# A change to a kernel

A Trainium2 kernel in raw Bass. Each change is traced through the code before it is run; then its result is given, and at the end why.

## The inputs

The reference program's inputs, by name, type and shape:

~~~text
x: float32 [6250, 256]
src: int32 [100000]
dst: int32 [100000]
L0_gnn_W1: float32 [6, 256, 256]
L0_gnn_b1: float32 [6, 256]
L0_gnn_g1: float32 [6, 256]
L0_gnn_be1: float32 [6, 256]
L0_gnn_W2: float32 [6, 256, 256]
L0_gnn_b2: float32 [6, 256]
L0_gnn_g2: float32 [6, 256]
L0_gnn_be2: float32 [6, 256]
L0_mix_kln_weight: float32 [8, 1, 32]
L0_mix_kln_bias: float32 [8, 1, 32]
L0_mix_vln_weight: float32 [8, 1, 32]
L0_mix_vln_bias: float32 [8, 1, 32]
L0_ffn_Wr: float32 [256, 8]
L0_ffn_br: float32 [8]
L0_ffn_W1: float32 [8, 256, 256]
L0_ffn_b1: float32 [8, 256]
L0_ffn_g1: float32 [8, 256]
L0_ffn_be1: float32 [8, 256]
L0_ffn_m1: float32 [8, 256]
L0_ffn_v1: float32 [8, 256]
L0_ffn_W2: float32 [8, 256, 256]
L0_ffn_b2: float32 [8, 256]
L0_ffn_g2: float32 [8, 256]
L0_ffn_be2: float32 [8, 256]
L0_ffn_m2: float32 [8, 256]
L0_ffn_v2: float32 [8, 256]
L0_ffn_Wo: float32 [8, 256, 256]
L0_ffn_bo: float32 [8, 256]
~~~

## The kernel

This version passes the check below. Parts that the changes do not touch are left out, as marked.

~~~python
from contextlib import ExitStack
import concourse.bass as bass
from concourse import mybir
ACT = mybir.ActivationFunctionType
ALU = mybir.AluOpType
AX = mybir.AxisListType
I16 = mybir.dt.int16
U16 = mybir.dt.uint16
BF16 = mybir.dt.bfloat16
FP8 = mybir.dt.float8e4
F32 = mybir.dt.float32
F32R = mybir.dt.float32r
I32 = mybir.dt.int32
N = 6250
C = 256
E = 100000
LAYERS = 6
HEADS = 8
EXPERTS = 8
NB = 49
LASTB = N - 128 * (NB - 1)
CH = 500
NCH = 13
HC = 250
NG = 4
GN = CH * NG
GW = 125
GJ = 17
NGW = GN // GW
NGU = NGW * GJ
NHC = (N - GN) // HC
NDC = (N - GN + CH - 1) // CH
NTB = 5
TILES = (NB + NTB - 1) // NTB
RING = 5
# ... lines 36 to 41 stand in the diff
NR = (NGU + 127) // 128
NWA = NWT + NR
CODES = NB * WIN
ROWS = 782
T8ROWS = E // 8 + 1 + 16 * GJ
PKLEN = 8 * (T8ROWS - 1) + 128
TAILR = (PKLEN - E) // 128
TAIL = 1750
NS_0, NS_G, NS_H = 6, 7, 3
FC = 512
NFC = 13
STEPS = NFC * EXPERTS
EC = 125
NEC = E // EC
class Lane:
    def __init__(self, sem):
        self.sem = sem
        self.n = 0
        self.code = []
        self.waited = {}
    def wait(self, *tokens):
        for t in tokens:
            if t is None:
                continue
            sem, value = t
            if self.waited.get(sem.name, 0) < value:
                self.waited[sem.name] = value
                self.code.append(lambda e, sem=sem, value=value: e.wait_ge(sem, value))
    def do(self, fn, *tokens):
        self.wait(*tokens)
# ... lines 72 to 75 left out
    def quiet(self, fn, *tokens):
        self.wait(*tokens)
        self.code.append(fn)
    def dma(self, slot, out, in_, *tokens):
        self.wait(*tokens)
# ... lines 81 to 84 left out
    def dma_words(self, slot, out, in_, *tokens):
        self.wait(*tokens)
# ... lines 87 to 90 left out
    def gather(self, slot, out, table, index, rows, *tokens):
        self.wait(*tokens)
# ... lines 93 to 98 left out
    def last(self):
        return (self.sem, self.n)
# ... lines 101 to 107 left out
def tt(q, out, a, b, op, *w):
    return q.do(lambda e: e.tensor_tensor(out, a, b, op=op), *w)
def tsc(q, out, a, s1, s2, op0, op1, *w):
    if op1 is None:
        return q.do(lambda e: e.tensor_scalar(out, a, s1, None, op0=op0), *w)
    return q.do(lambda e: e.tensor_scalar(out, a, s1, s2, op0=op0, op1=op1), *w)
# ... lines 114 to 125 left out
def add8(q, out, a, b, *w):
    return q.do(lambda e: e.tensor_tensor(out, a, b, op=ALU.add, saturate=False), *w)
def acopy8(q, out, a, *w):
    return q.do(lambda e: e.activation(out, a, ACT.Copy, saturate=False), *w)
# ... lines 130 to 133 left out
def mmd(q, out, lhsT, rhs, start, stop, *w):
    return q.do(lambda e: e.matmul(out, lhsT, rhs, start=start, stop=stop, skip_group_check=True), *w)
def tr(q, out, a, ident, *w):
    return q.do(lambda e: e.transpose(out, a, ident), *w)
def bcast(ap, axis, shape):
    return ap.unsqueeze(axis).to_broadcast(shape)
# ... lines 140 to 145 left out
def gnn_program(nc, x, src, dst, gW1, gb1, gg1, gbe1, gW2, gb2, gg2, gbe2,
# ... lines 147 to 155 left out
    pkd = dram("pkd", [PKLEN], I32)
# ... lines 157 to 159 left out
    ad = dram("ad", [NHC, 128, NB, HC], FP8)
# ... lines 161 to 165 left out
    PS = ctx.enter_context(nc.psum_tensor("PS", [128, 8, 512], F32))
    V, A, T, G, S = (Lane(sem(n)) for n in ("v_m", "a_m", "t_m", "g_m", "s_m"))
# ... lines 168 to 172 left out
    def landed(*names):
        return [(slots[k].sem, slots[k].n) for k in names if k in slots]
    def rows_of(b):
        return 128 if b < NB - 1 else LASTB
    ident = sb("ident", [128, 128], F32)
# ... lines 178 to 181 left out
    flag = sb("flag", [1, 1], I32)
    mid = ExitStack()
    gdst = sb("gdst", [128, NGU], F32, mid)
    gsrc = sb("gsrc", [128, NGU], I32, mid)
    iog = sb("iog", [128, GW], F32, mid)
    after = ExitStack()
# ... lines 188 to 190 left out
    scal = sb("scal", [128, 2, NWT * 128], BF16, mid)
# ... lines 192 to 210 left out
    prm = sb("prm", [120, C], F32, xs)
    diff = sb("diff", [128, 128], I32, xs)
    ii = sb("ii", [128, 256], I32, xs)
    ones = sb("ones", [128, 128], F32, xs)
    e1 = sb("e1", [128, NWA, 128], I32, xs)
    e2 = sb("e2", [128, NWA, 128], I32, xs)
    ti = sb("ti", [128, NWT, 128], I32, xs)
    blk = sb("blk", [128, NWT, 128], I32, xs)
# ... lines 219 to 226 left out
    iot2 = sb("iot2", [128, CODES, 2], BF16, win)
# ... lines 228 to 231 left out
    bad = sb("bad", [128, 4], F32, edg)
    mcol = sb("mcol", [128, 7], I32, edg)
    mcf = sb("mcf", [128, 7], F32, edg)
    thr = sb("thr", [128, NWA, 128], I16, edg)
    less = [sb(f"less{i}", [128, NWA, 128], BF16, edg) for i in range(2)]
# ... lines 237 to 239 left out
    w5i = sb("w5i", [128, NWA], I32, edg)
    cnt2 = sb("cnt2", [128, NWA], F32, edg)
    rowi = sb("rowi", [128, 2, NWA], I32, edg)
    rw = sb("rw", [128, 3, NR], I32, edg)
    gs = sb("gs", [128, NR, 128], F32, edg)
    lastr = sb("lastr", [128, 2, NR], F32, edg)
    off = sb("off", [128, NWA], F32, edg)
    dd = sb("dd", [128, NWA, 128], F32, edg)
    ok = sb("ok", [128, NWT, 128], F32, edg)
    code = sb("code", [128, NWT, 128], F32, edg)
    slo = sb("slo", [128, NWT, 128], F32, edg)
    key = sb("key", [128, NWT, 128], U16, edg)
    eq = [sb(f"eq{i}", [128, NWT, 128], BF16, edg) for i in range(3)]
    b23 = sb("b23", [128, 2 * NWT + NR], F32, edg)
    edg.close()
    U = sb("U", [128, RING, 500], F32R, win)
# ... lines 256 to 259 left out
    bst = sb("bst", [128, 2, N // HC, 6], F32, win)
# ... lines 261 to 265 left out
    A8 = [sb(f"A8{i}", [128, NB, HC], FP8, build) for i in range(2)]
    LB = [sb(f"LB{i}", [128, 2, 128, 2], BF16, build) for i in range(2)]
    RB = [sb(f"RB{i}", [128, 2, CODES, 2], BF16, build) for i in range(2)]
# ... lines 269 to 275 left out
    At = [sb(f"At{i}", [128, 2, NTB, HC], FP8, strm) for i in range(3)]
# ... lines 277 to 283 left out
    def mixer_memory(scope, tag):
# ... lines 285 to 288 left out
        return dict(
# ... lines 290 to 329 left out
    GP = {k: 6 * i for i, k in enumerate(("b1", "g1", "be1", "b2", "g2", "be2"))}
    FP = {k: 36 + 8 * i for i, k in enumerate(("b1", "g1", "be1", "m1", "v1", "b2", "g2", "be2", "m2", "v2"))}
# ... lines 332 to 350 left out
    thi = e1[:, :, :]
    t_thi = G.do(lambda e: e.iota(thi[:, 0:NWT, :], [[128 * WIN, NWT], [WIN, 128]], base=GN, channel_multiplier=0))
    t_thg = G.do(lambda e: e.iota(thi[:, NWT:NWA, :], [[128, NR], [1, 128]], base=0, channel_multiplier=0))
    t_w5i = G.do(lambda e: e.iota(w5i[:, 0:NWT], [[128 * WIN, NWT]], base=GN, channel_multiplier=WIN))
# ... lines 355 to 364 left out
    t_th = copy(V, thr[:, 0:NWT, :], thi[:, 0:NWT, :], t_thi)
    t = window_of(V, thi[:, NWT:NWA, :], t_thg)
    t_th = tsc(V, thr[:, NWT:NWA, :], thi[:, NWT:NWA, :], float(GW), None, ALU.mult, None, t)
    t_mcf = copy(V, mcf[:, :], mcol[:, :], t_mcol)
    t_less = [None, None]
    def count_rows(k):
        t = tsc(V, less[k % 2][:, :, :], thr[:, :, :], mcf[:, k:k + 1], None, ALU.is_gt, None, t_mcf, t_th, t_less[k % 2])
        for c in range(NWA):
            t_less[k % 2] = mmd(T, PS[:, 0, c:c + 1], less[k % 2][:, c, :], oneb[:, :], k == 0 and c == 0,
                                k == 6 and c == NWA - 1, t, t_oneb)
# ... lines 375 to 377 left out
    t_r1f = tsc(V, off[:, :], PS[:, 0, 0:NWA], 128.0, float(E - 128), ALU.mult, ALU.min, t_cnt1)
# ... lines 379 to 381 left out
    t_pkd = S.dma(slot("pkd"), pkd[0:E].rearrange("(p q) -> p q", q=800), srci[:, :], t_pk)
    t_pkd = S.dma(slot("pkd"), pkd[E:PKLEN].rearrange("(p q) -> p q", q=128), tail[:, :], t_tail)
# ... lines 384 to 386 left out
    t_w5 = tsc(V, w5i[:, NWT:NWA], rw[:, 1, :], float(GW), None, ALU.mult, None, t, t_w5i)
    t = stt(V, rw[:, 2, :], rw[:, 1, :], float(-GJ), rw[:, 0, :], ALU.mult, ALU.add, t)
    t_last = tsc(V, lastr[:, 0, :], rw[:, 2, :], float(GJ - 1), None, ALU.is_equal, None, t)
# ... lines 390 to 393 left out
    def norm_scale(g0, g1):
# ... lines 395 to 397 left out
        t_m = tt(V, st[:, b, 2], st[:, b, 2], st[:, b, 5], ALU.add, t)
        t_d2 = stt(V, tmp[:, b], tmp[:, b], 0.25, tmp[:, b], ALU.mult, ALU.mult, t_d)
        t_s = tt(V, st[:, b, 1], st[:, b, 1], st[:, b, 4], ALU.add, t_d)
        t = stt(V, va[:, b], st[:, b, 2], 1.0 / C, tmp[:, b], ALU.mult, ALU.add, t_m, t_d2)
# ... lines 402 to 410 left out
    def norm_scale_g(g0, g1):
# ... lines 412 to 414 left out
        t_m = tt(G, st[:, b, 2], st[:, b, 2], st[:, b, 5], ALU.add, t)
        t_d = tt(G, tmp[:, b], tmp[:, b], tmp[:, b], ALU.mult, t_d)
        t_m = tsc(G, st[:, b, 2], st[:, b, 2], 1.0 / C, 1e-5, ALU.mult, ALU.add, t_m)
        t_d = tsc(G, tmp[:, b], tmp[:, b], 0.25, None, ALU.mult, None, t_d)
        t = tt(G, va[:, b], st[:, b, 2], tmp[:, b], ALU.add, t_m, t_d)
# ... lines 420 to 440 left out
        e_ = min(2 * q + 2, NB)
# ... lines 442 to 451 left out
    t_ones = memset(G, ones[:, :], 1.0)
    t_id = tsc(G, ident[:, :], diff[:, :], 0.0, None, ALU.is_equal, None, t_diff)
    t_idb = copy(G, idb[:, :], ident[:, :], t_id)
    t_iog = copy(G, iog[:, :], ii[:, 0:GW], t_ii)
    for j in range(2):
        t_iot = copy(G, iot2[:, :, j], ii[:, 0:CODES], t_ii)
    for k in range(NWA):
        t_e1 = G.gather(slot("e1"), e1[:, k, :], dst.unsqueeze(1), rowi[:, 0, k:k + 1], E, t_r1, t_th)
    S.wait(t_e1)
    for g in range(5, NB // GB):
        fetch_x(g)
    for i, p in enumerate((gb1, gg1, gbe1, gb2, gg2, gbe2)):
        t_prm = S.dma(slot("prm"), prm[6 * i:6 * i + 6, :], p)
    for i, p in enumerate((fb1, fg1, fbe1, fm1, fv1, fb2, fg2, fbe2, fm2, fv2)):
        t_prm = S.dma(slot("prm"), prm[36 + 8 * i:44 + 8 * i, :], p)
    for i, p in enumerate((klw, klb, vlw, vlb)):
        t_prm = S.dma(slot("prm"), prm[116 + i:117 + i, :], p.rearrange("h o d -> o (h d)"))
# ... lines 469 to 478 left out
    t = tt(V, dd[:, :, :], e1[:, :, :], bcast(w5i[:, :], 2, [128, NWA, 128]), ALU.is_lt, t_e1, t_w5)
    t = red(V, cnt2[:, :], dd[:, :, :], ALU.add, t)
    t = tt(V, rowi[:, 1, :], off[:, :], cnt2[:, :], ALU.add, t, t_r1f)
    t_r2 = tt(V, rowi[:, 1, NWT:NWA], rowi[:, 1, NWT:NWA], rw[:, 2, :], ALU.add, t, t_rw)
    for k in range(NWA):
        t_e2 = G.gather(slot("e2"), e2[:, k, :], pkd.unsqueeze(1), rowi[:, 1, k:k + 1], PKLEN - 127, t_r2, t_pkd)
    t_gat = G.last()
# ... lines 486 to 488 left out
    t_bad = memset(V, bad[:, :], 0.0)
    t = tt(V, junk[0:125, 0:799], dsti[:, 1:800], dsti[:, 0:799], ALU.is_lt, t_dst)
    t_bad = tt(V, bad[0:124, 1:2], dnx[0:124, :], dsti[0:124, 799:800], ALU.is_lt, t_dnx, t_bad)
    for a in range(0, 799, 128):
        b = min(a + 128, 799)
        t_junk = mmd(T, PS[0:b - a, 0, 32:33], junk[0:125, a:b], oneb[0:125, :], a == 0, b == 799, t, t_oneb, t_r1f)
    for m in range(2):
        t = tr(T, PS[:, 1, 120 * m:120 * (m + 1)], prm[:, 128 * m:128 * (m + 1)], ident[0:120, 0:120], t_prm, t_id)
    t_pT = acopy(A, pT[:, :, :].rearrange("p a b -> p (a b)"), PS[:, 1, 0:240], t)
    for g in range(3, 4):
        norm_rows(g, A)
        norm_high(g)
    DD, E2 = dd[:, 0:NWT, :], e2[:, 0:NWT, :]
    t = tsc(V, e1[:, :, :], e2[:, :, :], 8191, None, ALU.bitwise_and, None, t_e2)
    t_dda = tt(V, dd[:, :, :], e1[:, :, :], bcast(w5i[:, :], 2, [128, NWA, 128]), ALU.subtract, t)
    t = tsc(V, ti[:, :, :], E2, 13, 127, ALU.logical_shift_right, ALU.bitwise_and, t_e2)
    t_slo = copy(V, slo[:, :, :], ti[:, :, :], t)
    t_blk = tsc(V, blk[:, :, :], E2, 20, None, ALU.logical_shift_right, None, t_e2)
    t_e2s = tsc(V, e2[:, :, :], e2[:, :, :], 13, None, ALU.logical_shift_right, None, t, t_blk)
    t_code = stt(V, code[:, :, :], DD, float(NB), blk[:, :, :], ALU.mult, ALU.add, t_dda, t_blk)
    t_gs = copy(V, gs[:, :, :], e2[:, NWT:NWA, :], t_e2s)
    for g in range(4, NB // GB):
        norm_rows(g, G)
    ev, turns = [None, None], [0]
    def turn_out(what, tw, to, n_):
        for a in range(0, n_, 256):
            j = turns[0]
            b = min(a + 256, n_)
            for k in range(a, b, 128):
                r = min(128, b - k)
                t = tr(T, PS[:, 2 + j % 2, k - a:k - a + r], what[0:r, k // 128, :], ident[0:r, 0:r], tw, t_id, ev[j % 2])
            ev[j % 2] = acopy(A, to[:, a:b], PS[:, 2 + j % 2, 0:b - a], t)
# ... lines 521 to 526 stand in the diff
    t = tsc(V, ok[:, :, :], DD, -1.0, 6.0, ALU.max, ALU.min, t_dda)
    t_key = stt(V, key[:, :, :], e2[:, 0:NWT, :], 8.0, ok[:, :, :], ALU.mult, ALU.add, t, t_e2s)
    t_eq = [None] * 3
    for j in range(1, 11):
        i = j % 3
        t = tt(V, eq[i][:, :, 0:128 - j], key[:, :, j:128], key[:, :, 0:128 - j], ALU.is_equal, t_key, t_eq[i])
        for bank, a, b in ((4, 0, 4), (5, 4, NWT)):
            t_eq[i] = mmd(T, PS[:, bank, 0:128 * (b - a)].rearrange("p (w q) -> p w q", q=128)[:, :, 0:128 - j], idb[:, :],
                          eq[i][:, a:b, 0:128 - j], j == 1, j == 10, t, t_idb)
# ... lines 536 to 541 stand in the diff
    t = tsc(V, b23[:, NWT:2 * NWT], b23[:, NWT:2 * NWT], 4.0, None, ALU.is_ge, None, t)
# ... lines 543 to 553 stand in the diff
    for q in range(EARLY // 2):
        first_h(q, G)
    t_low = G.last()
    put_rows(G, "xlo", 1, hlo, 0, EARLY, t_low)
    t_early = landed("xhi", "xlo")
    def keep_rows(S):
        slot("xnd").n = 0
        for a, b in ((0, 3), (3, 5), (5, 7)):
            rows_out(S, "xnd", xnd, XN, GB * a, GB * b, x_tok["xn", b - 1], x_tok["xn", a])
        return landed("xnd")
# ... lines 564 to 570 stand in the diff
        t1c, t1r, kbr = mem["t1c"], mem["t1r"], mem["kbr"]
        use = {}
        tok = {}
        def start():
            for i in range(2):
                tok["ones"] = memset(V, th[i][:, :, 128:129], 1.0, *ready)
        def sums_fetch(b):
            u, r = b % 2, rows_of(b)
            tok["x", b] = S.dma(slot(f"xq{tag}{u}"), xq[u][0:r, :], xnd[128 * b:128 * b + r, :], use.get(("x", u)), *ready)
        def sums_a(b):
            u, r = b % 2, rows_of(b)
            xh = xq[u][0:r, :].rearrange("p (h d) -> p h d", d=32)
            full = [r, HEADS, 32]
            m_, v_, s_, q_ = (hm[0:r, i, :] for i in range(4))
            t = red(V, m_, xh, ALU.add, tok["x", b], V.last())
            t = tsc(V, m_, m_, 1.0 / 32.0, None, ALU.mult, None, t)
            t = use["x", u] = tt(V, xc[0:r, :, :], xh, bcast(m_, 2, full), ALU.subtract, t)
            tok["sq"] = act(A, sq[0:r, :, :], xc[0:r, :, :], ACT.Square, 0.0, 1.0, t, tok.get("v"))
        def sums_v(b):
            u, r = b % 2, rows_of(b)
            m_, v_, s_, q_ = (hm[0:r, i, :] for i in range(4))
            t = tok["v"] = red(V, v_, sq[0:r, :, :], ALU.add, tok["sq"])
            t = tsc(V, v_, v_, 1.0 / 31.0, None, ALU.mult, None, t)
            t2 = tsc(V, s_, half[0:r, 0:HEADS], -1.0, None, ALU.mult, None, t)
            tok["root"] = tt(G, s_, v_, s_, ALU.pow, t2)
        def sums_c(b):
            u, r = b % 2, rows_of(b)
            v_, s_, q_ = (hm[0:r, i, :] for i in range(1, 4))
# ... lines 599 to 604 left out
        def sums_t(b):
            u, r = b % 2, rows_of(b)
            t, q_ = tok["q"], hm[0:r, 3, :]
            tok["t", b] = tt(V, th[u][0:r, :, 0:128].rearrange("p m (h d) -> p m h d", d=32),
                             xc[0:r, :, :].rearrange("p (m h) d -> p m h d", h=4),
                             bcast(q_.rearrange("p (m h) -> p m h", h=4), 3, [r, 2, 4, 32]), ALU.mult, t, use.get(("t", u)))
        def sums_b(b, start_, stop_):
            u, r = b % 2, rows_of(b)
            for m in range(2):
                use["t", u] = mmd(T, PS[:, bank, 129 * m:129 * m + 129], th[u][0:r, m, 0:128], th[u][0:r, m, 0:129],
                                  start_ and m == 0, stop_ and m == 1, tok["t", b], tok["ones"])
# ... lines 616 to 625 left out
        def products_fetch():
# ... lines 627 to 631 left out
            for i, p in enumerate((vlw, vlb)):
                S.dma(slot("mix" + tag), vwb[:, i, :, :].rearrange("p a b -> p (a b)"),
                      bcast(p.rearrange("h o d -> (h o d)"), 0, [128, C]), *w)
            tok["par"] = S.dma(slot("mix" + tag), kbr.rearrange("p a b -> p (a b)"), klb.rearrange("h o d -> o (h d)"))
        def products():
            vw, vb = vwb[:, 0, :, :], vwb[:, 1, :, :]
            for m in range(2):
                t_r = tr(T, PS[0:1, bank, 128 * m:128 * (m + 1)], t1c[:, m:m + 1], ident[:, :], tok["T2"])
            t = tt(V, t1r, PS[0:1, bank, 0:256].rearrange("p (m d) -> p m d", m=2), vw[0:1, :, :], ALU.mult, t_r, tok["par"])
            t = stt(V, t1r, vb[0:1, :, :], float(N), t1r, ALU.mult, ALU.add, t)
            for m in range(2):
                t_rk = mmd(T, PS[:, bank, 256 + 128 * m:256 + 128 * (m + 1)], kbr[:, m, :], t1r[:, m, :], True, True, t)
            for m in range(2):
# ... lines 645 to 649 left out
                tok["KV"] = tt(V, k_, k_, ident[:, :], ALU.add, t)
# ... lines 651 to 656 left out
        def out_fetch_p(b):
            u, r = b % 2, rows_of(b)
            tok["p", b] = S.dma(slot(f"xp{tag}{u}"), xp[u][0:r, :, :],
                                x[128 * b:128 * b + r, :].rearrange("p (m d) -> p m d", m=2), tok["KV"],
                                *landed(f"pd{tag}{u}"))
        def out_a(b):
            u, r = b % 2, rows_of(b)
            for m in range(2):
                t = tr(T, PS[:, bank, 128 * m:128 * m + r], xq[u][0:r, 128 * m:128 * (m + 1)], ident[0:r, 0:r],
# ... lines 666 to 670 left out
        def out_b(b):
            u, r = b % 2, rows_of(b)
            for m in range(2):
                t = mmd(T, PS[0:r, bank, 128 * m:128 * (m + 1)], xnT[u][:, m, 0:r], KV[:, m, :], True, True, tok["xnT", b],
# ... lines 675 to 679 left out
        return dict(start=start, sums_fetch=sums_fetch, sums_a=sums_a, sums_v=sums_v, sums_t=sums_t, sums_c=sums_c, sums_b=sums_b, keep=keep, products_fetch=products_fetch,
                    products=products, out_fetch_x=out_fetch_x, out_fetch_p=out_fetch_p, out_a=out_a, out_b=out_b)
    def expert_weights(V, A, S, st_, hi, lo, tag, *ready):
        use = [None, None]
        def piece(e_, j):
            w = (fW1, fW2, fWo)[j]
            t = S.dma(slot("fst" + tag), st_[:, :, :], w[e_].rearrange("(k p) m -> p k m", p=128), use[0], *ready)
            def split():
                t1 = acopy(A, hi[:, :, :], st_[:, :, :], t, use[1], *ready)
                t2 = use[0] = tt(V, lo[:, :, :], st_[:, :, :], hi[:, :, :].bitcast(F32), ALU.subtract, t1, use[1])
                S.dma(slot("fsw" + tag), whd[e_, j], hi[:, :, :].bitcast(F32), t1)
                use[1] = S.dma(slot("fsw" + tag), wld[e_, j], lo[:, :, :].bitcast(F32), t2)
            return split
        return piece
    def short_windows():
        V, A, T, G, S = (Lane(sem(n)) for n in ("v_w", "a_w", "t_w", "g_w", "s_w"))
        for q in (V, A, T, G, S):
            q.wait(*pro_end)
        w_use = [None]
        w_tok = [None]
        w_dma = [None]
        def fetch_weights(w):
            w_dma[0] = S.dma(slot("wst"), wst[:, :, :], w.rearrange("(k p) m -> p k m", p=128), w_tok[0])
        def split_weights():
            high_weights()
            low_weights()
        def high_weights():
            w_tok[0] = acopy(A, Wh[:, :, :], wst[:, :, :], w_dma[0], w_use[0])
        def low_weights():
            t = w_tok[0]
# ... lines 710 to 751 stand in the diff
        ring_n = [0]
        agg_free = [None, None]
        def cast(view, nb, n, eng, *tw):
            u = ring_n[0] % RING
            ring_n[0] += 1
            dst_ = U[:, u, 0:nb * n]
            if len(view.shape) == 4:
                dst_ = dst_.rearrange("p (b h d) -> p b h d", b=nb, d=HC)
            else:
                dst_ = dst_.rearrange("p (b d) -> p b d", b=nb)
            return u, (acopy if eng is A else copy)(eng, dst_, view, *tw, ring_free[u])
        def sums_at(ch):
            if ch["l"] == 0:
                return PS[:, ch["bank"], 0:2 * HC].rearrange("p (m n) -> p m n", m=2)[:, :, 0:ch["n"]]
            return PS[:, ch["bank"]:ch["bank"] + 2, 0:ch["n"]]
        def products(u, t, blocks, ch, first, last):
            n, to = ch["n"], sums_at(ch)
            for k, b in enumerate(blocks):
                rhs = U[:, u, k * n:(k + 1) * n]
                for m in range(2):
                    for i, h in enumerate((hhi, hlo)):
                        start_ = first and k == 0 and i == 0 and (m == 0 or ch["l"] > 0)
                        end_ = k == len(blocks) - 1 and i == 1
                        tok = (mmd if end_ and m == 1 else mm)(
                            T, to[:, m, :], h[:, b, 128 * m:128 * (m + 1)], rhs, start_,
                            last and end_, t, h_tok[b], agg_free[ch["i"] % 2])
            ring_free[u] = tok
            return tok
        def split3(to, m, xa, xb, n, halves, *w):
            for k in range(2):
                for j, (l_, r_) in enumerate(((Wh, xa), (Wl, xa), (Wh, xb))):
                    t = (mmd if k == 1 and j == 2 else mm)(
# ... lines 784 to 788 left out
        def mlp1_high(ch):
            n = ch["n"]
            ch["x"] = zsH, zsH[:, :, HC:2 * HC] if ch["l"] == 0 else zsL
            ch["in"] = ZT[:, :, ch["d0"]:ch["d0"] + n] if ch["bank"] is None else sums_at(ch)
# ... lines 793 to 801 left out
        def mlp1_out(ch, m):
            return PS[:, 4, HC * m:HC * m + ch["n"]] if ch["l"] == 0 else PS[:, 4 + m, 0:ch["n"]]
# ... lines 804 to 811 left out
        def mlp1_bias(ch):
            n, d0, b = ch["n"], ch["d0"], GP["b1"] + ch["l"]
            ch["z"] = [act(A, ZT[:, m, d0:d0 + n], mlp1_out(ch, m), ACT.Identity, pT[:, m, b:b + 1], 1.0, ch["z1"][m], ch["zs"],
                           *ch["tail"]) for m in range(2)]
            mlp_free[:] = ch["z"]
        def mlp1_stats(ch):
            n, d0 = ch["n"], ch["d0"]
            for m in range(2):
                ch["st"] = V.do(lambda e, m=m: e.bn_stats(bst[:, m, ch["i"], :], ZT[:, m, d0:d0 + n]), ch["z"][m])
        mlp1 = [mlp1_high, mlp1_low, mlp1_products, mlp1_bias, mlp1_stats]
        gat = {2: None, 5: None, 6: None}
        gat.update(mm=[None] * NS_H, bank=None, zt=None, self_=None, zw=None, turn=[None, None])
        def gather_layer(l, table, *ready):
# ... lines 825 to 832 left out
            def fetch(u):
                if u < NGU:
                    g = u % ns
                    to = hs[g][:, :, :].rearrange("p a c -> p (a c)").bitcast(F32) if l == 0 else Gr[:, g, :]
                    row_tok[u] = G.gather(slot(f"gat{g}"), to, xhl if l == 0 else hd, gsrc[:, u:u + 1], N,
                                          (mm_tok if l == 0 else split_tok).get(u - ns), *ready)
            def split(u):
                if u < NGU:
                    g, s_ = u % ns, u % NS_H
                    t_mm = mm_tok.get(u - NS_H)
                    split_tok[u] = tsc(V, oh[s_], iog[:, :], gdst[:, u:u + 1], None, ALU.is_equal, None, t_mm, *ready)
# ... lines 844 to 859 left out
            def product(u):
# ... lines 861 to 863 left out
                gat["mm"][u % NS_H] = mm_tok[u] = t = mmd(T, PS[0:GW, bank, 0:2 * C], oh[u % NS_H], rows, j == 0, j == GJ - 1,
# ... lines 865 to 870 left out
            def turn_w(w):
                bank = banks[w % 2]
                for m in range(2):
                    t = tr(T, PS[:, bank, GW * m:GW * (m + 1)], zw[:, 128 * m:128 * (m + 1)], ident[0:GW, 0:GW], gat["sum"])
# ... lines 875 to 879 left out
                if w % per == per - 1:
                    i = w // per
                    groups.append(dict(d0=GW * per * i, n=GW * per, i=(NHC if l == 0 else NDC) + i, l=l, bank=None, agg=gat["bank"],
# ... lines 883 to 888 left out
        def bn(nch, gi, bi, oS, oB, beside, *w):
# ... lines 890 to 894 left out
            t_m = tsc(V, bmv[:, :, 0], bmv[:, :, 0], -1.0, None, ALU.mult, None, t)
# ... lines 896 to 901 left out
            for m in range(2):
                t_b = stt(V, oB[:, m:m + 1], oS[:, m:m + 1], bmv[:, m, 0:1], pT[:, m, bi:bi + 1], ALU.mult, ALU.add, t, t_m)
# ... lines 904 to 964 left out
        for l in range(LAYERS):
            relu_tok = {}
            def relu(g):
                a, b = (256 * g, 256 * g + 256) if g < 2 else (512 * (g - 1), min(512 * g, N))
                if a < N:
                    for m in range(2):
                        relu_tok[g] = act(A, ZT[:, m, a:b], ZT[:, m, a:b], ACT.Relu, bnB[:, m:m + 1], bnS[:, m:m + 1], t_bn2)
            def turn(q):
                bank = 6 + q % 2
                e_ = min(2 * q + 2, NB)
                r = 128 if e_ < NB else LASTB
                nb = e_ - 2 * q
                for k in range(nb):
                    for m in range(2):
                        a = 128 * (2 * q + k)
                        t = tr(T, PS[0:r, bank, 256 * k + 128 * m:256 * k + 128 * (m + 1)], ZT[:, m, a:a + r], ident[:, :],
                               relu_tok[q if q < 2 else q // 2 + 1], bank_free[bank])
                view = PS[0:r, bank, 0:256 * nb].rearrange("p (b c) -> p b c", b=nb)
                t = acopy(A, hhi[0:r, 2 * q:e_, :], view, t)
                t = tt(V, hlo[0:r, 2 * q:e_, :], view, hhi[0:r, 2 * q:e_, :].bitcast(F32), ALU.subtract, t)
                bank_free[bank] = t
                for k in range(2 * q, e_):
                    h_tok[k] = t
                rows = Gr[0:r, 2 * (q % 2):2 * (q % 2) + nb, :]
                t = tt(G, rows, hhi[0:r, 2 * q:e_, :].bitcast(F32), hlo[0:r, 2 * q:e_, :].bitcast(F32), ALU.add, t,
                       gat["turn"][q % 2], *strm_ready)
                to = hd[256 * q:256 * q + r * nb, :]
                gat["turn"][q % 2] = S.dma(slot(f"hw{q % 2}"), to.rearrange("(b p) c -> p b c", b=nb), rows, t)
# ... lines 993 to 1002 stand in the diff
                build_end(0)
                a8_dma = [None, None]
                a8_up = [[None, None], [None, None]]
                split_weights()
                fetch_weights(gW2[0])
            else:
                chunks = [dict(d0=GN + CH * i, n=min(CH, N - GN - CH * i)) for i in range(NDC)]
                if l == 1:
                    mix[0] = mixer(V, A, T, G, S, mixw, 7, "w", *strm_ready, *t_xnd)
                if l <= 4:
                    side = mixer_pieces(l)
                else:
                    piece[0] = expert_weights(V, A, S, fst, fsh, fsl, "w", V.last(), A.last(), *landed("pdw0", "pdw1", "xqw0", "xqw1"))
                    side = weight_pieces()
                    aff_steps = []
                    side += [lambda: None, lambda: aff_steps.extend(affine(V, G, V.last(), *landed("fsww")))]
                    side += [lambda: aff_steps.pop(0)()] * 4
            n_side, n_unit = len(side), 0
            n_units = NB * (NDC - 2)
            units = []
            for i, ch in enumerate(chunks):
                ch.update(i=i, bank=(2 if l else 1) * (i % 2), l=l, tail=())
                step = 2 if l == 0 else 1
                mine = [list(range(b, min(b + step, NB))) for b in range(0, NB, step)]
                units += [dict(ch=ch, k=k, blocks=b, first=k == 0, last=k == len(mine) - 1) for k, b in enumerate(mine)]
            def cast_unit(w):
                ch, k, blocks = w["ch"], w["k"], w["blocks"]
                i, n, b0, nb = ch["i"], ch["n"], blocks[0], len(blocks)
                if l == 0:
                    on_act = k % 2 == 1
                    w["u"], w["t"] = cast(A8[i % 2][:, b0:b0 + nb, :], nb, n, A if on_act else V, a8_tok[i])
                    a8_up[i % 2][on_act] = w["t"]
                    return
                nh = n // HC
# ... lines 1037 to 1040 left out
                view = At[s_][:, 0:nh, o:o + nb, :].rearrange("p h b d -> p b h d") if nh > 1 else At[s_][:, 0, o:o + nb, :]
                w["u"], w["t"] = cast(view, nb, n, V if i == 0 or k % (3 if l < 3 else 2) == 0 else A, tile["t"])
                at_use[s_].append(w["t"])
            tiles = [dict(ch=ch, b0=b0, slot=j % 3) for j, (ch, b0) in enumerate((c_, b_) for c_ in chunks for b_ in range(0, NB, NTB))]
            def fetch_tile(j):
                if j < len(tiles):
# ... lines 1047 to 1049 left out
                    for h in range(ch["n"] // HC):
                        tile["t"] = S.dma(slot(f"at{s_}"), At[s_][:, h, 0:tb, :], ad[(ch["d0"] - GN) // HC + h, :, b0:b0 + tb, :],
# ... lines 1052 to 1066 left out
            if l == 0:
                g_from, g_to = 30, 25 * (NHC - TAIL // HC + 1) + 4
# ... lines 1069 to 1071 left out
            for idx in range(len(units) + LEAD):
# ... lines 1073 to 1084 left out
                if l == 0 and i + 1 < NHC and k <= BUILD_STEPS:
                    for j in range(25):
                        if 25 * k <= j * BUILD_STEPS < 25 * (k + 1):
                            build_step(i + 1, j)
                    if k == BUILD_STEPS:
                        build_end(i + 1)
                        a8_free[i % 2] = [a8_dma[i % 2], *a8_up[i % 2]]
# ... lines 1092 to 1094 left out
                if n == g_from:
                    g_steps, groups = gather_layer(l, *((xnd, h_tok[NB - 1], *t_xnd, *landed("xhi", "xlo")) if l == 0 else
                                                        (hd, *landed("hw0", "hw1"), *strm_ready)))
                    g_all = len(g_steps)
                while g_steps and (g_all - len(g_steps)) * (g_to - g_from) < g_all * (n - g_from + 1):
# ... lines 1100 to 1103 left out
                if l > 0 and i > 0:
                    n_unit += 1
                    while side and k not in (0, 1, at_k, at_k + 1) and (n_side - len(side)) * n_units < n_side * n_unit:
                        side.pop(0)()
                if prev is not None:
                    if k == 0 and l == 0:
                        A.wait(*t_xnd)
                    if k == 7 and l == 0 and prev["d0"] + HC > N - TAIL:
# ... lines 1112 to 1124 left out
            if l == LAYERS - 1:
                fetch_small(S, T.last(), *landed("fsww"))
# ... lines 1127 to 1138 left out
            if l == 0:
                ad_done = landed("ad0", "ad1")
                strm_ready = [V.last(), A.last(), T.last(), *ad_done]
                at_use = [strm_ready for _ in range(3)]
            n_st = NHC + 2 * NG if l == 0 else NDC + NG
# ... lines 1144 to 1149 left out
            bk_free = [[*mlp_free, gat["bank"]], [bank_free[6], bank_free[7], gat["bank"], V.last()],
                       agg_free if l == 0 else [agg_free[0]], [agg_free[1], gat["bank"], bank_free[3]]]
# ... lines 1152 to 1154 left out
            def second_prep(c):
                d0, n = second[c]
                xa, xb = bufs[c % 3]
                t = [act(A, ZT[:, m, d0:d0 + n], ZT[:, m, d0:d0 + n], ACT.Relu, b1B[:, m:m + 1], b1S[:, m:m + 1], t_bn1)
                     for m in range(2)]
                if c == 0:
                    two[c] = []
                    for m in range(2):
                        t_h = copy(V, xa[:, m, 0:n], ZT[:, m, d0:d0 + n], t[m], *buf_free[c])
                        two[c].append(tt(V, xb[:, m, 0:n], ZT[:, m, d0:d0 + n], xa[:, m, 0:n].bitcast(F32), ALU.subtract, t_h,
# ... lines 1165 to 1167 left out
                t = copy(V, xa[:, :, 0:n], ZT[:, :, d0:d0 + n], t, *buf_free[c % 3])
                two[c] = [tt(q, xb[:, m, 0:n], ZT[:, m, d0:d0 + n], xa[:, m, 0:n].bitcast(F32), ALU.subtract, t,
                             *buf_free[c % 3]) for m, q in ((0, V), (1, G))]
            second = [(0, HC)] + [(d0, CH) for d0 in range(HC, N - CH, CH)] + [(N - 2 * HC, HC), (N - HC, HC)]
# ... lines 1172 to 1174 left out
            for c in range(n2):
                d0, n = second[c]
# ... lines 1177 to 1180 left out
                tm = [split3(PS[:, banks[p] + m, 0:n], m, xa, xb, n, two[c], w_tok[0], *bk_free[p]) for m in range(2)]
                buf_free[c % 3] = [tm[1]]
                bk_free[p] = []
                for m in range(2):
                    o = ZT[:, m, d0:d0 + n]
                    t = act(A, o, PS[:, banks[p] + m, 0:n], ACT.Identity, pT[:, m, GP["b2"] + l:GP["b2"] + l + 1], 1.0, tm[m], *two[c])
                    bk_free[p].append(t)
                    t_st = V.do(lambda e, m=m, c=c, o=o: e.bn_stats(bst[:, m, c, :], o), t)
                if l == LAYERS - 1:
                    S.dma(slot(f"z2w{min(c, 3)}"), z2d[:, :, d0:d0 + n].rearrange("m p n -> p m n"), ZT[:, :, d0:d0 + n], t)
                    if c in (2, 3):
                        load(S, ck[c - 2], V.last(), *landed("z2w0", "z2w1", *["z2w2"] * (c - 2)))
            if l == LAYERS - 1:
                fetch_experts(S, range(EXPERTS // 2, EXPERTS))
            w_use[0] = zs_free[0] = tm[1]
            ring_free[0:4] = [tm[1]] * 4
            at_use = [[*buf_free[2], *a] for a in at_use]
            mlp_free = [A.last(), A.last()]
            bank_free = {3: None, 6: A.last(), 7: A.last()}
            agg_free = [A.last(), A.last()]
            keep_busy(T, 10, *bk_free[2])
            if l + 1 < LAYERS:
                high_weights()
            t_bn2 = bn(n2, GP["g2"] + l, GP["be2"] + l, bnS, bnB, low_weights if l + 1 < LAYERS else lambda: None, t_st)
        end = [V.last(), A.last(), T.last(), G.last()] + landed("z2w0", "z2w1", "z2w2", "z2w3", "wst", "ad0", "ad1", "at0", "at1", "at2", "fsww", "pdw0", "pdw1", "hw0", "hw1", "zw")
        for q in (V, A, T, G, S):
            q.wait(*end)
        return V, A, T, G, S
# ... lines 1209 to 1215 stand in the diff
        for b in range(NB):
            M["sums_fetch"](b)
            M["sums_a"](b)
            M["sums_v"](b)
            M["sums_c"](b)
            M["sums_t"](b)
            M["sums_b"](b, b == 0, b == NB - 1)
        M["keep"](True)
        M["products_fetch"]()
        M["products"]()
        for b in range(NB):
            M["out_fetch_x"](b)
            M["out_fetch_p"](b)
            M["out_a"](b)
            M["out_b"](b)
        piece = expert_weights(V, A, S, f_st, f_hi, f_lo, "s")
        for e_ in range(EXPERTS):
            for j in range(3):
                piece(e_, j)()
        t_si = S.dma(slot("si"), si[:, :], src.rearrange("(p q) -> p q", q=NEC))
        t_si = S.dma(slot("si"), di[:, :], dst.rearrange("(p q) -> p q", q=NEC))
        t = G.do(lambda e: e.iota(lmi[:, :], [[1, EC]], base=0, channel_multiplier=-1))
        t2 = G.do(lambda e: e.iota(tri[:, :], [[0, 1]], base=N, channel_multiplier=1))
        t_lm = tsc(V, lm[:, :], lmi[:, :], 0.0, None, ALU.is_lt, None, t)
        t_trf = copy(V, trf[:, :], tri[:, :], t2)
        for b in range(NB):
            r = rows_of(b)
            t_hd = S.dma(slot("hd"), hd[128 * b:128 * b + r, :], XN[0:r, b, :])
        t_ready = [t_si, t_lm, t_trf]
        def emit_edges(l, t_hd):
            S.dma(slot("zd"), zd[N:N + 128, :], hd[0:128, :], t_hd)
            t_zd = S.dma(slot("zd"), zd[0:N, :], hd)
            for q in (V, T, G):
                q.wait(t_zd, t_hd, *t_ready)
# ... lines 1250 to 1268 left out
            def pe(e):
                with e.Fori(0, NEC):
                    e.wait_ge(qs["pe"], 1)
                    e.sem_clear(qs["pe"])
                    e.transpose(PS[0:EC, 0, 0:EC], cf[:, 0:1].to_broadcast([EC, EC]), ident[0:EC, 0:EC]).then_inc(qs["tr"], 1)
                    e.wait_ge(qs["S"], 1)
                    e.sem_clear(qs["S"])
# ... lines 1276 to 1278 left out
            def dve(e):
# ... lines 1280 to 1283 left out
                with e.Fori(0, NEC) as i:
# ... lines 1285 to 1291 left out
                    step(e.tensor_scalar(SM[:, :], PS[0:EC, 0, 0:EC], cf[:, 0:1], None, op0=ALU.is_equal), 4)
                    e.sem_inc(qs["S"], 1)
# ... lines 1294 to 1312 left out
        def mlp(Wt, bias, src_of, store):
            for c in range(NCH):
                n = min(CH, N - CH * c)
                rhs, tw = src_of(c, n)
                for m in range(2):
                    for k in range(2):
                        t = mmd(T, PS[:, 4 + m, 0:n], Wt[:, k, 128 * m:128 * (m + 1)], rhs[:, k, 0:n], k == 0, k == 1,
# ... lines 1320 to 1332 left out
        for l in range(LAYERS):
            for i, w in enumerate((gW1, gW2)):
                t_W = S.dma(slot("W_s"), W[i][:, :, :], w[l].rearrange("(k p) m -> p k m", p=128), T.last())
            t_z = emit_edges(l, t_hd)
            def from_zd(c, n):
                for m0 in range(0, n, 128):
                    r = min(128, n - m0)
                    t = S.dma(slot("zb"), zb[0:r, :], zd[CH * c + m0:CH * c + m0 + r, :], t_z, T.last())
                    for m in range(2):
                        t_t = tr(T, PS[:, 2, 128 * m:128 * m + r], zb[0:r, 128 * m:128 * (m + 1)], ident[0:r, 0:r], t, A.last())
                    acopy(A, zt[:, :, m0:m0 + r], PS[:, 2, 0:256].rearrange("p (m n) -> p m n", m=2)[:, :, 0:r], t_t)
                return zt, A.last()
            T.wait(t_W)
# ... lines 1346 to 1358 left out
            if l < LAYERS - 1:
                for b in range(NB):
# ... lines 1361 to 1364 left out
                    for m in range(2):
                        t2 = tr(T, PS[0:r, 3, 128 * m:128 * (m + 1)], zt[:, m, 0:r], ident[:, :], t)
# ... lines 1367 to 1370 left out
        fetch_small(S, V.last(), A.last(), T.last(), *landed("fsws", "z2d", "zd", "hd", "zb", "W_s", "pds0", "pds1"))
# ... lines 1372 to 1375 left out
        for q in (V, A, T, G, S):
            q.wait(*end)
# ... lines 1378 to 1390 left out
    sb("gap", [128, (2 * NGU + GW + 128 * NWT + 2 * N + GW) - (14 * FC + 13 * C + 8 * EXPERTS + 288) + 8], F32, ffn)
# ... lines 1392 to 1413 left out
    for c in range(NFC):
        n0 = max(0, FC * c - FC // 2)
        n = min(N, FC * c + FC // 2) - n0
        ck.append(dict(c=c, u=c % 2, n0=n0, n=n, blocks=[(k, 128 * k, min(128, n - 128 * k)) for k in range((n + 127) // 128)]))
    def affine(V, G, *ready):
        pieces = []
        for s, (b, g_, be, m_, v_) in enumerate((("b1", "g1", "be1", "m1", "v1"), ("b2", "g2", "be2", "m2", "v2"))):
# ... lines 1421 to 1435 left out
    use = {}
# ... lines 1437 to 1452 left out
    def fetch_small(S, *ready):
        S.dma(slot("wr"), wrs[:, :, :], fWr.rearrange("(k p) m -> p k m", p=128), *ready)
        S.dma(slot("br"), br_b[:, :], bcast(fbr, 0, [128, EXPERTS]))
# ... lines 1456 to 1458 left out
        for e_ in which:
# ... lines 1460 to 1464 left out
    V, A, T, G, S = (Lane(sem(n)) for n in ("v_f", "a_f", "t_f", "g_f", "s_f"))
    t_w = [landed(f"we{e_}")[0] for e_ in range(EXPERTS)]
    t_wrs, t_br = landed("wr", "br")
# ... lines 1468 to 1479 left out
    def split3(bank, wa, wb, xa, xb, m, n, *w):
        for k in range(2):
            for i, (l_, r_) in enumerate(((wa, xa), (wb, xa), (wa, xb))):
                t = (mmd if k == 1 and i == 2 else mm)(
# ... lines 1484 to 1490 left out
    def prep1(d, half_):
        u = d["u"]
        for k, o, r in d["blocks"][2 * half_:2 * half_ + 2]:
            bk = 6 + k % 2
            for m in range(2):
                t = tr(T, PS[0:r, bk, 128 * m:128 * (m + 1)], zc[u][:, m, o:o + r], ident[:, :], d["bn"], t_df, use.get(bk))
            use["zc", u] = t
            t = tt(V, acc[u][0:r, k, :], PS[0:r, bk, 0:C], ptc[u][0:r, k, :], ALU.add, t, d["p"], *landed(f"out{u}"))
# ... lines 1499 to 1508 left out
    def prep3(d):
        u, n = d["u"], d["n"]
        for m in range(2):
            for k, o, r in d["blocks"]:
                t = tr(T, PS[:, 6 + m, o:o + r], xl[0:r, k, 128 * m:128 * (m + 1)], ident[0:r, 0:r], d["xl"], use.get(6 + m))
# ... lines 1514 to 1516 left out
    def prep4(d):
        u, n = d["u"], d["n"]
        for q in range(2):
            mm(T, PS[0:16, 6, 0:n], wr2[:, q, :], xh[u][:, q, 0:n], q == 0, False, d["x"], aff["wr"], use.get(6))
            t = (mmd if q else mm)(T, PS[0:EXPERTS, 6, 0:n], wr2[:, q, 0:EXPERTS], xo[u][:, q, 0:n], False, q == 1)
        d["lg"] = use[6] = copy(V, lg[:, 0:n], PS[0:16, 6, 0:n], t, use.get("lg"))
    def prep5(d):
        u, nb = d["u"], len(d["blocks"])
        w_, mx_ = sw[u][:, 0:nb, :], mx[:, 0:nb]
        full = [128, nb, EXPERTS]
        for k, o, r in d["blocks"]:
            t = use["lg"] = tr(T, PS[0:r, 7, 16 * k:16 * k + 16], lg[:, o:o + r], ident[0:16, 0:16], d["lg"], use.get(7))
        parts = PS[:, 7, 0:16 * nb].rearrange("p (k j e) -> p k j e", j=2, e=EXPERTS)
        t = tt(V, w_, parts[:, :, 0, :], bcast(br_b[:, :], 1, full), ALU.add, t, t_br, use.get(("sw", u)))
        t = use[7] = tt(V, w_, parts[:, :, 1, :], w_, ALU.add, t)
        t = red(V, mx_, w_, ALU.max, t)
        t = tt(V, w_, w_, bcast(mx_, 2, full), ALU.subtract, t)
# ... lines 1534 to 1536 left out
        d["sw"] = tt(V, w_, w_, bcast(mx_, 2, full), ALU.mult, t)
# ... lines 1538 to 1540 left out
    def prep6(d):
        for k, o, r in d["blocks"]:
            t2 = tr(T, PS[0:72, 7, 128 * k:128 * k + r], swp[0:r, k, :].bitcast(F32), ident[0:r, 0:r], d["swp"], use.get(7))
# ... lines 1544 to 1546 left out
    def prep7(d):
        u = d["u"]
        for k, o, r in d["blocks"]:
            bk, h_ = 6 + k // 2, 256 * (k % 2)
            t = use["swT"] = mmd(T, PS[0:r, bk, h_:h_ + C], swT[:, k, 0:r], bo3[:, :], True, True, d["swT"], aff["bo"], use.get(bk))
# ... lines 1552 to 1556 left out
        d, e_ = ck[g // EXPERTS], g % EXPERTS
# ... lines 1558 to 1568 left out
        d, e_ = ck[g // EXPERTS], g % EXPERTS
# ... lines 1570 to 1576 left out
    def last_mm(g):
        d, e_ = ck[g // EXPERTS], g % EXPERTS
        u, v = d["u"], g % 2
        for k, o, r in d["blocks"]:
            bk, h_ = 4 + k // 2, 256 * (k % 2)
            for q in range(2):
                for i, (l_, r_) in enumerate(((hh[1][v], wh), (hh[1][v], wl), (hl[1][v], wh))):
                    t = (mmd if q == 1 and i == 2 else mm)(
# ... lines 1585 to 1589 left out
        d, e_ = ck[g // EXPERTS], g % EXPERTS
# ... lines 1591 to 1607 left out
        c, e_ = divmod(g, EXPERTS)
# ... lines 1609 to 1629 left out
    S.wait(*landed("out0", "out1"))
    experts = [V, A, T, G, S]
    with nc.Block() as block:
        def engine(i):
            def program(e):
                common[i].run(e)
                e.wait_ge(*t_flag)
                short = e.value_load(flag[0:1, 0:1], min_val=0, max_val=1)
# ... lines 1638 to 1653 left out
def kernel(**inputs):
# ... lines 1655 to 1664 left out
    for i, (shape, dtype) in enumerate(_OUTS):
# ... lines 1666 to 1671 left out
~~~

## The check

Each version is built for the chip and then run in the instruction-level simulator with its race detector on. The run must end, and the outputs must be finite and agree with the reference within bounds. A version can fail by a data race, a semaphore race, a deadlock, NaN or inf, wrong values, a read of memory that it has not written, or a refusal by the build. The simulator fills memory that was never written with NaN and refuses most reads of bytes that still belong to an earlier tile. The race detector takes semaphore waits and drains, with what follows from them, as order. Queue order serves between TensorE's matmuls and transposes, except in the row-tile case below; on another engine it does not order a compute instruction's write after an earlier compute instruction's read, whatever the distance. It also counts as data races, when nothing orders them, two engines on one PSUM bank and 32-partition quadrant, reads included; two matmuls from different row tiles of one tiling mode into one bank and quadrant; and two Pool instructions in which different Q7 cores both read or both write the same 16 partitions, the cores being counted from each operand's start partition. A wait on an engine's compute instruction covers its earlier compute instructions. Most reads of SBUF or PSUM bytes last written under another tensor's name are refused, padding included.

## Change 1, to the kernel above

~~~diff
--- before.py
+++ after.py
@@ -36,6 +36,7 @@
 LEAD = 4
 BUILD_STEPS = 20
 EARLY = 26
+BUILT = 12
 MLP_AT = (0, 1, 4, 7, 9)
 WIN = 5
 NWT = -((GN - N) // (128 * WIN))
@@ -521,6 +522,45 @@
             turns[0] += 1
     turn_out(slo, t_slo, scal[:, 0, :], 128 * NWT)
     turn_out(code, t_code, scal[:, 1, :], 128 * NWT)
+    t_scal = A.last()
+    lr_tok = [None, None]
+    lr_free = [None, None]
+    a8_free = [[], []]
+    a8_tok = {}
+    pair_tok = {}
+    build_free = dict.fromkeys(range(8))
+    def builders(V, A, T):
+        def one_hots(i, g):
+            u = (13 * i + g) % 2
+            w0, np_ = 50 * i + 4 * g, min(2, 25 - 2 * g)
+            for x_, (dst_, width) in enumerate(((LB[u], 128), (RB[u], CODES))):
+                full = [128, np_, width, 2]
+                what = scal[:, x_, w0:w0 + 2 * np_].rearrange("p (g x) -> p g x", x=2)
+                lr_tok[u] = tt(V, dst_[:, 0:np_, :, :], bcast(iot2[:, 0:width, :], 1, full), bcast(what, 2, full),
+                               ALU.is_equal, lr_free[u], t_scal, t_iot)
+        def build_pair(i, j):
+            u = (13 * i + j // 2) % 2
+            bank = (6, 7, 3)[(25 * i + j) % 3] if i else (6, 7, 1, 2, 3)[j % 5]
+            for x_ in range(2):
+                t_m = mmd(T, PS[:, bank, CODES * x_:CODES * (x_ + 1)], LB[u][:, j % 2, :, x_], RB[u][:, j % 2, :, x_],
+                          True, True, lr_tok[u], build_free[bank])
+            lr_free[u] = t_m
+            view = A8[i % 2][:, :, 10 * j:10 * j + 10].rearrange("p b (x d) -> p x b d", x=2)
+            pair_tok[i] = build_free[bank] = acopy8(
+                A, view, PS[:, bank, 0:2 * CODES].rearrange("p (x d b) -> p x b d", x=2, b=NB), t_m, *a8_free[i % 2])
+        def build_step(i, j):
+            if j % 2 == 0 and (j < 24 or i + 1 < NHC):
+                one_hots(*((i, j // 2 + 1) if j < 24 else (i + 1, 0)))
+            build_pair(i, j)
+        def build_end(i):
+            d = d0 = GN + HC * i
+            while d < d0 + HC:
+                e_ = min(d0 + HC, (d // 128 + 1) * 128)
+                seg = A8[i % 2][:, d // 128, d - d0:e_ - d0]
+                t = add8(V, seg, seg, ident[:, d % 128:d % 128 + e_ - d], pair_tok[i])
+                d = e_
+            a8_tok[i] = t
+        return one_hots, build_step, build_end
     t_b2 = tsc(V, b23[:, 0:NWT], dd[:, 0:NWT, 127], float(WIN), None, ALU.is_lt, None, t_dda)
     t = tsc(V, lastr[:, 1, :], dd[:, NWT:NWA, 127], float(GW), None, ALU.is_lt, None, t_dda)
     t_b1 = tt(V, b23[:, 2 * NWT:2 * NWT + NR], lastr[:, 0, :], lastr[:, 1, :], ALU.mult, t, t_last)
@@ -536,6 +576,12 @@
     for g in range(4, NB // GB):
         norm_high(g)
     t_hi = A.last()
+    turn_out(gs, t_gs, gsrc, NGU)
+    turn_out(dd[:, NWT:NWA, :], t_dda, gdst, NGU)
+    pro_end = [V.last(), A.last(), T.last(), t_gat] + landed("pkd", "e1", "e2", "prm")
+    one_hots, build_step, build_end = builders(V, A, T)
+    build_free[1], build_free[2], build_free[3] = t_pT, A.last(), A.last()
+    one_hots(0, 0)
     for bank, a, b in ((4, 0, 4), (5, 4, NWT)):
         t = red(V, b23[:, NWT + a:NWT + b], PS[:, bank, 0:128 * (b - a)].rearrange("p (w q) -> p w q", q=128)[:, :, 0:127],
                 ALU.add, t_eq[10 % 3])
@@ -543,11 +589,12 @@
     t_bad = copy(V, bad[:, 0:1], PS[:, 0, 32:33], t_junk, t_bad)
     t = red(V, bad[:, 2:3], b23[:, :], ALU.add, t, t_b2, t_b1, t_bad)
     t = red(V, bad[:, 3:4], bad[:, 0:3], ALU.add, t)
-    t = mmd(T, PS[0:1, 0, 16:17], bad[:, 3:4], ones[:, 0:1], True, True, t, t_r2, t_ones)
-    turn_out(gs, t_gs, gsrc, NGU)
-    turn_out(dd[:, NWT:NWA, :], t_dda, gdst, NGU)
-    t_act2 = A.last()
-    t_flag = tsc(V, flag[:, :], PS[0:1, 0, 16:17], 0.0, None, ALU.is_equal, None, t)
+    for j in range(BUILT):
+        build_step(0, j)
+        if j == 1:
+            t = mmd(T, PS[0:1, 0, 16:17], bad[:, 3:4], ones[:, 0:1], True, True, t, t_r2, t_ones)
+        if j == 4:
+            t_flag = tsc(V, flag[:, :], PS[0:1, 0, 16:17], 0.0, None, ALU.is_equal, None, t)
     S.wait(t_e2)
     for a, b in ((0, 3), (3, 5), (5, 7)):
         put_rows(S, "xhi", 0, hhi, GB * a, GB * b, x_tok["hi", b - 1])
@@ -564,7 +611,7 @@
     def keep_busy(T, n, *w):
         for _ in range(n):
             mm(T, PS[:, 0, 0:128], ident[:, :], ident[:, :], True, True, *w)
-    pro_end = [V.last(), t_act2, T.last(), t_gat] + landed("pkd", "e1", "e2", "prm")
+    all_end = [V.last(), A.last(), T.last(), t_low]
     common = [V, A, T, G, S]
     def mixer(V, A, T, G, S, mem, bank, tag, *ready):
         xq, xc, sq, th, hm, bm, vwb, KV = (mem[k] for k in ("xq", "xc", "sq", "th", "hm", "bm", "vwb", "KV"))
@@ -710,42 +757,8 @@
             w_tok[0] = tt(V, Wl[:, :, :], wst[:, :, :], Wh[:, :, :].bitcast(F32), ALU.subtract, t, w_use[0])
         fetch_weights(gW1[0])
         t_xnd = keep_rows(S)
-        bank_free = dict.fromkeys(range(8))
-        lr_tok = [None, None]
-        lr_free = [None, None]
-        a8_free = [[], []]
-        a8_tok = {}
-        pair_tok = {}
-        def one_hots(i, g):
-            u = (13 * i + g) % 2
-            w0, np_ = 50 * i + 4 * g, min(2, 25 - 2 * g)
-            for x_, (dst_, width) in enumerate(((LB[u], 128), (RB[u], CODES))):
-                full = [128, np_, width, 2]
-                what = scal[:, x_, w0:w0 + 2 * np_].rearrange("p (g x) -> p g x", x=2)
-                lr_tok[u] = tt(V, dst_[:, 0:np_, :, :], bcast(iot2[:, 0:width, :], 1, full), bcast(what, 2, full),
-                               ALU.is_equal, lr_free[u])
-        def build_pair(i, j):
-            u = (13 * i + j // 2) % 2
-            bank = (6, 7, 3)[(25 * i + j) % 3] if i else (6, 7, 0, 1, 2, 3)[j % 6]
-            for x_ in range(2):
-                t_m = mmd(T, PS[:, bank, CODES * x_:CODES * (x_ + 1)], LB[u][:, j % 2, :, x_], RB[u][:, j % 2, :, x_],
-                          True, True, lr_tok[u], bank_free[bank])
-            lr_free[u] = t_m
-            view = A8[i % 2][:, :, 10 * j:10 * j + 10].rearrange("p b (x d) -> p x b d", x=2)
-            pair_tok[i] = bank_free[bank] = acopy8(
-                A, view, PS[:, bank, 0:2 * CODES].rearrange("p (x d b) -> p x b d", x=2, b=NB), t_m, *a8_free[i % 2])
-        def build_step(i, j):
-            if j % 2 == 0 and (j < 24 or i + 1 < NHC):
-                one_hots(*((i, j // 2 + 1) if j < 24 else (i + 1, 0)))
-            build_pair(i, j)
-        def build_end(i):
-            d = d0 = GN + HC * i
-            while d < d0 + HC:
-                e_ = min(d0 + HC, (d // 128 + 1) * 128)
-                seg = A8[i % 2][:, d // 128, d - d0:e_ - d0]
-                t = add8(V, seg, seg, ident[:, d % 128:d % 128 + e_ - d], pair_tok[i])
-                d = e_
-            a8_tok[i] = t
+        bank_free = build_free
+        one_hots, build_step, build_end = builders(V, A, T)
         def keep_counts(i, b0, b1):
             a8_dma[i % 2] = S.dma(slot(f"ad{i % 2}"), ad[i, :, b0:b1, :], A8[i % 2][:, b0:b1, :], a8_tok[i])
         ring_free = [None] * RING
@@ -993,10 +1006,9 @@
             side = []
             if l == 0:
                 chunks = [dict(d0=GN + HC * i, n=HC) for i in range(NHC)]
-                one_hots(0, 0)
-                for j in range(25):
+                for j in range(BUILT, 25):
                     build_step(0, j)
-                    if j == 0:
+                    if j == BUILT:
                         for q in range(EARLY // 2, NB // 2 + 1):
                             first_h(q, G)
                         put_rows(G, "xlo", 1, hlo, EARLY, NB, h_tok[NB - 1])
@@ -1209,7 +1221,7 @@
     def any_graph():
         V, A, T, G, S = (Lane(sem(n)) for n in ("v_s", "a_s", "t_s", "g_s", "s_s"))
         for q in (V, A, T, G, S):
-            q.wait(*pro_end, t_hi, t_low, *t_early)
+            q.wait(*pro_end, *all_end, *t_early)
         qs = {k: sem("q_" + k) for k in ("pool", "pe", "tr", "S", "mm", "z", "go", "rows", "old", "gat0", "zat0", "sct0", "gat1", "zat1", "sct1")}
         M = mixer(V, A, T, G, S, mem, 6, "s", *keep_rows(S))
         M["start"]()
~~~

### Trace

1. The hunks, in order.
   - `BUILT = 12` is new.
   - After `turn_out(code, ...)`, the build state and `builders(V, A, T)` move ahead of the lane split. They touch LB, RB, A8, scal and iot2. PSUM banks for i = 0 become (6, 7, 1, 2, 3)[j%5]. `t_scal` and `t_iot` become waits.
   - The two `turn_out` calls for gs and dd move before the bank 4/5 reductions. `pro_end` is taken there, and `one_hots(0, 0)` follows.
   - The flag matmul and flag compare are interleaved with build steps 0 to 11.
   - `all_end` is new.
   - `short_windows` calls `builders` with its own lanes, sets `bank_free = build_free` and starts at j = 12.
   - `any_graph` waits for `pro_end`, `all_end` and `t_early`.

2. Constants: NWT = 7, NGW = 16, NGU = 272, NR = 3, NWA = 10, NHC = 17, CODES = 245. One pair output is 2 × 245 = 490 fp32, inside a 512-column bank. Both matmuls use start and stop, so nothing accumulates across them. The second `first_mm` clears only bits, not data, as the Trainium skill's "PSUM — Partial Sum Buffer" states.

3. LB/RB rotation by hand.
   - `one_hots(0,0)` fills u=0.
   - j=0: `one_hots(0,1)` fills u=1, with `lr_free[1]` None. Pair 0 reads u=0.
   - j=1: pair 1 reads u=0 and sets `lr_free[0]`.
   - j=2: `one_hots(0,2)` rewrites u=0 after `lr_free[0]`. Pair 2 reads u=1.
   - j=10: `one_hots(0,6)` writes u=0 after pair 9. Pairs 10 and 11 read u=1.
   - j=12, in the window: `one_hots(0,7)` writes u=1 and waits for `lr_free[1]`, which is pair 11 on the old T semaphore. Pair 12 reads u=0 with `lr_tok[0]` from the old V lane.
   - j=24: `one_hots(1,0)` has u = 13 % 2 = 1, and pair 24 has u = 0.
   The token lists and dictionaries sit outside `builders`, so the tokens cross the lane change.

4. Are scal and iot2 written before the early read? scal is written by the two `turn_out` calls on A, and `t_scal = A.last()` follows both. `t_iot` is the second iot2 copy on G and covers the first. `lr_tok[u] = tt(... lr_free[u], t_scal, t_iot)` waits for both, which closes this.

5. Banks in the prologue.
   - Bank 6 (j=0) and bank 7 (j=1) have free token None; the printed prologue uses only banks 0 to 5.
   - Bank 1 (j=2) waits for `t_pT`, the only printed reader of the transposed parameters.
   - Banks 2 and 3 (j=3, 4) wait for `A.last()`, taken after all four `turn_out` calls.
   - Bank 0 holds the counts, the junk sum and the flag. V reads `PS[0:1, 0, 16:17]` while T and A are building. With bank 0 gone from the tuple, no pair enters it.
   - Banks 4 and 5 are read by V only, after `t_eq[10 % 3]`.
   No two engines meet in one bank.

6. Flag chain. `t` before the loop is the last reduction of bad. `build_step` has its own locals, so outer `t` survives. At j=1, T waits for V's bad reductions. V has already issued them, and they wait only for eq and junk matmuls placed earlier on T. At j=4, V waits for the flag matmul, issued at j=1. `one_hots(0,3)`, ahead of it, waits for pair 3, which needs only V tokens already issued and A's freeing of banks. No cycle.

7. Does the shorter `pro_end` lose protection? It no longer covers the reductions of b23 and bad, nor the flag matmul. The window lanes may overwrite edg memory through U. However, every engine runs `e.wait_ge(*t_flag)` after `common[i].run(e)`. `t_flag` is a V instruction later than all reads of bad, b23 and banks 4/5, and it depends on the flag matmul that reads ones. A wait covers V's earlier instructions. T's reads of gs and dd are in `T.last()` within `pro_end`. Closed.

8. Work left over after `t_flag`: one-hots, pairs and fp8 copies up to j=11. They touch LB, RB, A8 and banks 6, 7, 1, 2, 3. In the window:
   - Build reuse waits through `build_free`.
   - `add8` waits for `pair_tok[0]`, A's copy for j=24. It is later on the same engine than the copies for j=0 to 11, so it covers them although their semaphore is another.
   - Chunks 0 and 1 accumulate in banks 0 and 1 with `agg_free` None. Their products wait for a cast, the cast waits for `a8_tok`, and that waits for `pair_tok[0]`. Bank 1's last copy (j=22) is therefore finished.
   - Bank 2's last use is j=23. Gathers start at n=30, after T has waited for such casts.

9. `bank_free = build_free` is one object, so marks made by either user are seen by both. The later `bank_free = {3: ...}` rebinds only the local name, after layer 0 has finished building. i=1, j=0 takes (25)%3 = 1, bank 7, guarded by `build_free[7]`.

10. `any_graph`: `all_end` is taken after the loop, so `V.last()`, `A.last()` and `T.last()` cover the early writes and reads. Dropping `t_hi` loses nothing, since `A.last()` is later. `t_low` remains. The DMA tokens stay in `pro_end` and `t_early`.

11. SBUF overlap. edg is closed before U, and A8 and LB/RB are placed later, so A8 can lie over edg tensors. The bulk of edg is thr 2560, less 5120, gs 1536, dd 5120, ok/code/slo 10752, key 1792 and eq 5376, or 32256 bytes, with b23 near the end. Above the same base, U takes 10000, bst 1200 and A8 24500. LB then starts past 35700, beyond printed edg, if the build stack continues there and the unseen edg lines are small. A8[0] starts at 11200 plus unseen tensors.

12. Which edg tensors are still used once A copies pair 0? That copy waits for `t_m`. On T it follows the eq products and all `turn_out` transposes, and it waits for `lr_tok[0]`. This covers V's earlier reads of dd, ok, key and lastr, and its write of gs. Thus most of edg is finished before A8[0] is written. Only b23 and bad, plus ones in xs, are used afterwards. bad is among the first tensors of edg, below A8 on the printed sizes. b23 lies at about 32.3 KB on the listed sizes alone, and would race only if A8[0] covers it. On those sizes, A8[0] starting between roughly 20 and 32.5 KB would do so. Lines 256-259 and 261-265, and the xs/win placement, are left out, so this stays open, as does ones.

13. Moving `turn_out(gs)` and `turn_out(dd)` earlier: both wait for `t_gs` or `t_dda`, and `ev` orders their banks. gsrc and gdst are in mid, allocated ahead of xs. The output of 272 columns splits into 256 and 16. No change in values.

14. The later start of `first_h` for q ≥ 13, at j == BUILT, still runs exactly once, since the loop begins at 12. Later readers take `h_tok`, set in the same trace order, before the first products.

15. Weighing: no printed line gives a fault. The riskiest new access is A's copy into A8[0] during the prologue. Its wait on `t_m`, with the T and V work behind that, closes it against every edg tensor except b23 and bad. The remainder is the unseen placement of b23 and ones; if it went wrong, it would show as a data race or a refused read. The forecast is a pass, with that reserve.

Verdict before the run: it passes the check (chance of passing: 72 in 100).

### Result

The version passed the check.

## Why change 1 passed

A near version failed with a data race:

~~~text
PsumBankConflict: PSUM bank conflict (core 0): PE WRITE(PS) and the earlier Activation READ(PS) both use PSUM bank 2, partitions 0-31, and nothing orders them: the earlier instruction is Activation instruction #47 and engine PE is only synchronized with Activation instructions through #46.
Prior Instruction I-18931 : ACT Activation wait:S[t_m]>=118 out=[dt.float32@gdst_set:[[272, 128], [1, 256]]] in=[dt.float32@PS_set+1024:[[4096, 128], [1, 256]], 0, 1, 0] func=ActivationFunctionType.Copy  update:S[a_m]++1
[cut]
~~~

From that version to this one:

~~~diff
--- before.py
+++ after.py
@@ -581,4 +581,5 @@
     pro_end = [V.last(), A.last(), T.last(), t_gat] + landed("pkd", "e1", "e2", "prm")
     one_hots, build_step, build_end = builders(V, A, T)
+    build_free[1], build_free[2], build_free[3] = t_pT, A.last(), A.last()
     one_hots(0, 0)
     for bank, a, b in ((4, 0, 4), (5, 4, NWT)):
~~~

The easiest place to break is the first prologue pair in a bank that `turn_out` used. The twelve turns alternate banks 2 and 3. The two for `gdst` come last: 256 columns through bank 2, then 16 through bank 3. Each transpose waits only for the ACT copy two turns back, so TensorE is left unsynchronised with the last two copies. The only ACT wait in `one_hots` is `t_scal`, taken before the last four turns, so it does not cover those two copies.

The first pair in bank 2 is `build_pair(0, 3)`, whose bank guard is `build_free[bank]`. The line `build_free[1], build_free[2], build_free[3] = t_pT, A.last(), A.last()` makes it wait for the last `turn_out` copy, and that wait covers the earlier ones. Without the line the guard is None.

The near version's message names the 256-column ACT copy into `gdst_set` that reads bank 2, #47, with PE synchronised through #46, the copy before it. The matmul is not named; it is likely that of `j=3`. Bank 3 at `j=4` would be exposed the same way (not run alone). `t_pT` is older than #46, so bank 1 was already covered.

The rule comes from the message and from the Trainium skill's "PSUM — Partial Sum Buffer": two engines on one bank and quadrant must be ordered.

On a chip. No chip run of this version is shown, and a pass in the simulator leaves that open.

The trace in hindsight. The forecast was right. Step 5 decided it: bank 2 and bank 3 wait for `A.last()` taken after all four `turn_out` calls. The recount agrees: NWT 7, NGU 272, NWA 10, 32256 bytes of the listed edg tensors, 35700 bytes of U, bst and A8 together, bank 1 at j=22 and bank 2 at j=23. Steps 11, 12 and 15 rested on left-out allocations. The pass settles in the simulator that the early A8 copies race with neither `b23` nor `ones`. Step 15 ranked that A8 write as the riskiest access, while the near run shows the bank 2 guard to be where one missing line breaks the kernel.

To carry over. When PSUM work moves ahead of an old synchronisation point and brings a fresh table of bank tokens, check for each bank's first use that the table starts with the last reader on another engine, since alternating buffers leave the last two copies unwaited.
